# A change to a kernel

A Trainium2 kernel in raw Bass. Each change is traced through the code before it is run; then its result is given, and at the end why.

## The inputs

The reference program's inputs, by name, type and shape:

~~~text
x: float32 [16, 256, 256]
itok_B_0_6: int32 [16]
L0_cond_down_w: float32 [8, 256, 128]
L0_cond_down_b: float32 [8, 128]
L0_cond_up_w: float32 [8, 128, 256]
L0_cond_up_b: float32 [8, 256]
L0_cond_ln_g: float32 [8, 256]
L0_cond_ln_b: float32 [8, 256]
L0_ffn_gate_w: float32 [256, 8]
L0_ffn_gate_b: float32 [8]
L0_ffn_sh_w1: float32 [256, 1024]
L0_ffn_sh_b1: float32 [1024]
L0_ffn_sh_w2: float32 [1024, 256]
L0_ffn_sh_b2: float32 [256]
L0_ffn_ew1: float32 [8, 256, 1024]
L0_ffn_eb1: float32 [8, 1024]
L0_ffn_ew2: float32 [8, 1024, 256]
L0_ffn_eb2: float32 [8, 256]
~~~

## The kernel

This version passes the check below. Parts that the changes do not touch are left out, as marked.

~~~python
import itertools
from contextlib import ExitStack
import concourse.bass as bass
from concourse import mybir
F32 = mybir.dt.float32
F16 = mybir.dt.float16
I32 = mybir.dt.int32
U32 = mybir.dt.uint32
ALU = mybir.AluOpType
ACT = mybir.ActivationFunctionType
AX = mybir.AxisListType
B, S, D = 16, 256, 256
NE, I = 8, 1024
P = 128
NP = B // 2
TS = 256
NF = 2 * B * S // TS
NX = NF - 1 + NE
CAP = B * S + TS
ROWS = NE * CAP + TS
RH = 2 * D + 8
EXPMASK = 0x7F800000
TINY = 1e-30
NOWHERE = 1 << 20
NM = NE + 4
FIRST = -7
NS = 4 * NP
def base(p):
    return 7 * p // 2 + FIRST
def at(s, o):
    return [p for p in range(NP) if s - base(p) == o]
UNITS = [(NE, 0), (NE, 1)] + [(e, m) for e in range(NE) for m in range(2)]
NU = len(UNITS)
EARLY = 6
START = [-6, -2, 21, 23, 25, 27]
PACE = 8
def early(s, d):
    return [u for u in range(EARLY) if s == START[u] + d]
def late(n, c, d):
    return [u for u in range(EARLY, NU) if 4 * n + c - PACE * (u - EARLY) == d]
def adaln_moe(nc, x, xt, ids, wpack, vecs, gnb, gate_w, gate_b, w1, w2, b1, b2, out):
    ctx = ExitStack()
    with ctx:
        def sb(name, shape, dt):
            return ctx.enter_context(nc.sbuf_tensor(name, shape, dt))
        def sem(name):
            return ctx.enter_context(nc.semaphore(name))
        xs_d = nc.dram_tensor("xs_rows", (ROWS, RH // 2), I32, kind="Internal").ap()
        wreg = sb("wreg", [P, NE * 4096], F32)
        hf = sb("hf", [P, 4, 512], F32)
        hh = sb("hh", [P, 2, 4096], F16)
        hl = sb("hl", [P, 2, 4096], F16)
        stage = sb("stage", [P, 2, 2048], F32)
        xT16 = sb("xT16", [P, 3, 2048], F16)
        b2w = sb("b2w", [P, 2, 2, D], F32)
        b2t = sb("b2t", [P, 3, D], F32)
        b2s = sb("b2s", [P, D], F32)
        prm = sb("prm", [P, NE + 1, 16], F32)
        prme = sb("prme", [P, 3, 16], F32)
        ident = sb("ident", [P, P], F32)
        b1t = sb("b1t", [P, NE + 1, 8], F32)
        mxa = sb("mxa", [P, NM], F32)
        sm = sb("sm", [P, 20], F32)
        xgm = sb("xgm", [P, 6, 2, 4], F32)
        wsel = sb("wsel", [P, 4, 3, 2], F32)
        etab = sb("etab", [1, 4 * NX + NE], I32)
        we = wreg[:, :].bitcast(F16)
        weu = we.rearrange("p (e m h n) -> p e m h n", e=NE, m=2, h=2)
        wsh = weu[:, NE - 1, :, :, :]
        def carve(first, end, *sizes):
            ends = list(itertools.accumulate(sizes, initial=first))
            assert ends[-1] <= end, (ends[-1], end)
            return [wreg[:, a:a + n] for a, n in zip(ends, sizes)]
        SLOT = [4096 * i for i in range(NE + 1)]
# ... lines 75 to 99 left out
        MQ = MQ_.rearrange("p (r i q e) -> p r i q e", r=2, q=2, e=NE)
        PQ = PQ_.rearrange("p (i q e) -> p i q e", q=2, e=NE)
# ... lines 102 to 111 left out
        H = [ctx.enter_context(nc.psum_tensor(f"H{i}", [P, 512], F32)) for i in range(4)]
        Y = [ctx.enter_context(nc.psum_tensor(f"Y{i}", [P, 512], F32)) for i in range(2)]
        U = ctx.enter_context(nc.psum_tensor("U", [P, 512], F32))
        Z = ctx.enter_context(nc.psum_tensor("Z", [P, 512], F32))
        XS, XI, XM = sm[:, 0:1], sm[:, 1:2], sm[:, 2:3]
        HI_, TMP, WI, HB = sm[:, 3:4], sm[:, 4:5], sm[:, 5:6], sm[:, 6:7]
        XN, GM, TMP2 = sm[:, 7:8], sm[:, 8:9], sm[:, 9:10]
        small_max = sm[0:NM, 10:11]
        GS, GI, LS = sm[:, 11:12], sm[:, 14:15], sm[:, 15:16]
        M = H[3]
        LG = M[:, 0:64].rearrange("p (i n) -> p i n", i=4)
        RANK = M[:, 64:96].rearrange("p (i e) -> p i e", e=NE)
        COUNT = M[:, 96:104]
        def bound(u):
            return (M if u < 2 else U)[:, 0:P]
        def part(u):
            return sm[:, 16 + u % 2:17 + u % 2]
        def scale_of(u):
            return sm[:, 12 + u % 2:13 + u % 2]
        def unit_dst(u):
            ex, m = UNITS[u]
            return wsh[:, m, :, :] if ex == NE else weu[:, ex, m, :, :]
        def xT16_of(p):
            return xT16[:, p % 3, :].rearrange("p (a t) -> p a t", a=4)
        def xTe_of(n):
            return xT16[:, (0, 0, 2)[n % 3], (n % 3 == 1) * 1024:(n % 3 == 1) * 1024 + 1024].rearrange("p (a t) -> p a t", a=4)
# ... lines 138 to 140 left out
        def yo_of(n):
            return (hhw, hlw)[n % 2]
        def acc_of(b):
            return acc[:, b // 2 % 6, 2 * (b % 2):2 * (b % 2) + 2, :]
        def yb_of(b):
            return yb[:, b // 2 % 2, b % 2, :]
        def bc(ap, shape):
            return ap.broadcast_to(shape)
# ... lines 149 to 167 left out
        v_lo, v_acc, v_scale, v_low, v_ptab, v_etab = (sem("v_" + n) for n in ("lo", "acc", "scale", "low", "ptab", "etab"))
# ... lines 169 to 173 left out
        def scattered(eng):
            for i in range(3):
                eng.wait_ge(d_row[i], 16 * 8 * len(range(i, NP, 3)))
        def stored(eng):
            for i in range(6):
                eng.wait_ge(d_out[i], 32 * len(range(i, NP, 6)))
        def stage_source(u):
            ex, m = UNITS[u]
            dst = stage[:, u % 2, :]
            if m == 0:
                return w1[ex].rearrange("(k p) n -> p k n", p=P), dst.rearrange("p (k n) -> p k n", k=2)
            return w2[ex].rearrange("(k p) n -> p k n", p=P), dst.rearrange("p (k n) -> p k n", k=8)
        def sync_program(sp):
            def load_x(b):
                if b >= 12:
                    sp.wait_ge(d_out[b // 2 % 6], 32)
                sp.dma_start(acc_of(b), x[b].rearrange("(j p) d -> p j d", p=P)).then_inc(d_x[b % 12], 16)
            def load_xT(b):
                if b >= 3:
                    sp.wait_ge(p_z, b - 2)
                sp.dma_start(xT[:, b % 3, :], xt[b].rearrange("p k n -> p (k n)")).then_inc(d_xT[b % 3], 16)
            def load_adapter(b):
                if b >= 3:
                    sp.wait_ge(p_up, b - 2)
                    sp.wait_ge(q_xb, b - 2)
                r = sp.value_load(idt[0:1, b:b + 1], min_val=0, max_val=NE - 1)
                sp.dma_start(wpk[:, b % 3, :], wpack[bass.ds(r, 1), :, :].rearrange("a p n -> p (a n)")).then_inc(d_wp[b % 3], 16)
                sp.dma_start(ups[:, b % 3, :], vecs[bass.ds(r, 1), 0:D].broadcast_to([P, D])).then_inc(d_up[b % 3], 16)
            def load_gb(b):
                if b >= 4:
                    sp.wait_ge(q_xn, b - 3)
                r = sp.value_load(idt[0:1, b:b + 1], min_val=0, max_val=NE - 1)
                sp.dma_start(gbs[:, b % 4, :, :].rearrange("p q d -> p (q d)"), vecs[bass.ds(r, 1), D:3 * D].broadcast_to([P, 2 * D])).then_inc(d_gb[b % 4], 16)
            def turn_rows(p):
                sp.wait_ge(v_xl, p + 1)
                if p >= 3:
                    sp.wait_ge(p_h, 8 * (p - 2))
                    sp.wait_ge(p_lg, p - 2)
                for i in range(4):
                    sp.dma_start_transpose(xT16_of(p)[:, :, i * P:(i + 1) * P], xr[:, p % 3, i, 0:2 * D]).then_inc(d_tr[p % 3], 16)
            def load_stage(u):
                if u >= 2:
                    sp.wait_ge(v_low, u - 1)
                src, dst = stage_source(u)
                sp.dma_start(dst, src).then_inc(d_st[u % 2], 16)
            def store_out(b):
                sp.wait_ge(v_acc, b + 1)
                sp.dma_start(out[b].rearrange("(j p) d -> p j d", p=P), acc_of(b)).then_inc(d_out[b // 2 % 6], 16)
            def pad(e):
                r = sp.value_load(etab[0:1, 4 * NX + e:4 * NX + e + 1], min_val=0, max_val=ROWS - TS)
                sp.dma_start(xs_d[bass.ds(r, TS), :].rearrange("(j p) n -> p j n", p=P), zpad[:, :, :].bitcast(I32)).then_inc(d_pad, 16)
            def load_rows(n):
                if n == 0:
                    scattered(sp)
                    sp.wait_ge(d_pad, 16 * (NE + 1))
                if n < 3:
                    sp.wait_ge(p_h, 8 * (NP - 1))
                    sp.wait_ge(p_lg, NP - 1)
                else:
                    sp.wait_ge(pe_h, 4 * (n - 2))
                r = sp.value_load(etab[0:1, NX + n:NX + n + 1], min_val=0, max_val=ROWS - TS)
                sp.dma_start_transpose(xTe_of(n), xs_d[bass.ds(r, TS), 0:D].bitcast(F16)).then_inc(d_xe[n % 3], 16)
                if n >= 6:
                    sp.wait_ge(d_add, 32 * (n - 5))
                sp.dma_start(xgm[:, n % 6, :, :], xs_d[bass.ds(r, TS), D:RH // 2].bitcast(F32).rearrange("(j p) d -> p j d", p=P)).then_inc(d_me[n % 6], 16)
                if n >= 3:
                    sp.wait_ge(q_b2, 3 * (n - 2))
                e = sp.value_load(etab[0:1, n:n + 1], min_val=0, max_val=NE - 1)
                sp.dma_start(b2t[:, n % 3, :], b2[bass.ds(e, 1), :].broadcast_to([P, D])).then_inc(d_b2[n % 3], 16)
            sp.dma_start(idt[:, :], ids.rearrange("(a b) -> a b", a=1)).then_inc(d_ids, 16)
            load_xT(0)
            sp.wait_ge(d_ids, 16)
            load_adapter(0)
            load_x(0)
            load_xT(1)
            load_adapter(1)
            load_x(1)
            load_gb(0)
            load_gb(1)
            load_xT(2)
            load_adapter(2)
            load_x(2)
            load_x(3)
            for s in range(FIRST, NS):
                for p in at(s, 6):
                    turn_rows(p)
                for p in at(s, -2):
                    if p >= 2:
                        load_x(2 * p)
                        load_x(2 * p + 1)
                for p in at(s, -1):
                    if p >= 1:
                        load_xT(2 * p + 1)
                        load_gb(2 * p)
                        load_gb(2 * p + 1)
                        load_adapter(2 * p + 1)
                for p in at(s, 0):
                    if p + 1 < NP:
                        load_xT(2 * p + 2) if p else None
                for p in at(s, 2):
                    if 2 * p + 4 <= 2 * NP and p + 1 < NP and p:
                        load_adapter(2 * p + 2)
                if s >= 6 and s % 2 == 0:
                    store_out((s - 6) // 2)
                for u in range(2, EARLY):
                    if s == START[u] - 2:
                        load_stage(u)
                if s == 0:
                    sp.wait_ge(v_zpad, 1)
                    sp.dma_start(xs_d[NE * CAP:ROWS, :].rearrange("(j p) n -> p j n", p=P), zpad[:, :, :].bitcast(I32)).then_inc(d_pad, 16)
                    sp.dma_start(b2s[:, :], b2[NE:NE + 1, :].broadcast_to([P, D])).then_inc(d_b2s, 16)
                if s == 26:
                    sp.wait_ge(v_ptab, 1)
                    for e in range(NE):
                        pad(e)
                if s == 27:
                    sp.wait_ge(v_etab, 1)
                if s == 30:
                    for n in range(2):
                        load_rows(n)
            load_stage(EARLY)
            for b in range(B - 3, B):
                store_out(b)
            for n in range(NX + 1):
                if n + 2 < NX:
                    load_rows(n + 2)
                for c in range(4):
                    for u in late(n, c, -8):
                        load_stage(u)
            sp.wait_ge(d_add, 32 * NX)
        def gpsimd_program(pool):
            pool.memset(ident[:, :], 0.0).then_inc(q_set, 1)
            pool.memset(ones[:, :], 1.0).then_inc(q_set, 1)
            pool.memset(onesf[:, :], 1.0).then_inc(q_set, 1)
            pool.memset(half[:, :], -0.5).then_inc(q_set, 1)
            pool.wait_ge(q_set, 4)
            pool.affine_select(out=ident[:, :], in_=ident[:, :], compare_op=ALU.not_equal, fill=1.0, base=0,
                               pattern=[[-1, P]], channel_multiplier=1).then_inc(q_ident, 1)
            pool.affine_select(out=tri[:, :], in_=ones[:, :], compare_op=ALU.is_gt, fill=0.0, base=0,
                               pattern=[[1, P]], channel_multiplier=-1).then_inc(q_tri, 1)
            pool.iota(t3_[:, 0:NX].bitcast(I32), pattern=[[1, NX]], base=0, channel_multiplier=0).then_inc(q_iota, 1)
            def xb(b):
                pool.wait_ge(d_up[b % 3], 16 * (b // 3 + 1))
                pool.wait_ge(d_x[b % 12], 16 * (b // 12 + 1))
                if b >= 4:
                    pool.wait_ge(v_xl, b // 2 - 1)
                    pool.wait_ge(q_acc, b - 3)
                    pool.wait_ge(a_xh, b // 2 - 1)
                pool.tensor_tensor(yb_of(b).rearrange("p (j d) -> p j d", j=2), acc_of(b),
                                   bc(ups[:, b % 3, :].unsqueeze(1), [P, 2, D]), ALU.add).then_inc(q_xb, 1)
            def root(p):
                pool.wait_ge(v_var, p + 1)
                pool.tensor_tensor(rs[:, p % 2, 1, :], rs[:, p % 2, 0, :], half[:, :], ALU.pow).then_inc(q_root, 1)
            def rows(b):
                pool.wait_ge(v_t, b + 1)
                y = yb_of(b).rearrange("p (j d) -> p j d", j=2)
                pool.tensor_tensor(y, y, bc(gbs[:, b % 4, 1:2, :], [P, 2, D]), ALU.add).then_inc(q_xn, 1)
            def residual(b):
                pool.wait_ge(q_xn, b + 1)
                pool.tensor_tensor(acc_of(b), acc_of(b), yb_of(b).rearrange("p (j d) -> p j d", j=2), ALU.add).then_inc(q_acc, 1)
            def tokens(p):
                if p >= 3:
                    pool.wait_ge(d_row[p % 3], 16 * 8 * (p // 3))
                pool.iota(xr[:, p % 3, :, 2 * D + 6:RH].bitcast(I32), pattern=[[P, 4], [0, 1]], base=512 * p, channel_multiplier=1).then_inc(q_tok, 1)
            def scatter(p, i):
                pool.wait_ge(v_pos, p + 1)
                pool.wait_ge(v_meta, p + 1)
                pool.wait_ge(v_xl, p + 1)
                pool.wait_ge(q_tok, p + 1)
                for q in range(2):
                    pool.indirect_dma_start(xs_d, bass.IndirectOffsetOnAxis(pos[:, p % 3, i, q:q + 1], 0), xr[:, p % 3, i, :].bitcast(I32), None).then_inc(d_row[p % 3], 16)
            for s in range(FIRST, NS):
                for p in at(s, 10):
                    scatter(p, 2)
                    scatter(p, 3)
                for p in at(s, 3):
                    root(p)
                for p in at(s, 5):
                    rows(2 * p)
                    rows(2 * p + 1)
                for p in at(s, 0):
                    xb(2 * p)
                for p in at(s, 1):
                    xb(2 * p + 1)
                for p in at(s, 6):
                    residual(2 * p)
                    residual(2 * p + 1)
                    tokens(p)
                for p in at(s, 9):
                    scatter(p, 0)
                    scatter(p, 1)
            def weigh_bias(n):
                pool.wait_ge(v_sel, n + 1)
                pool.wait_ge(d_b2[n % 3], 16 * (n // 3 + 1))
                if n >= 2:
                    pool.wait_ge(v_yo, n - 1)
                for j in range(2):
                    pool.tensor_scalar(b2w[:, n % 2, j, :], b2t[:, n % 3, :], wsel[:, n % 4, 0, j:j + 1], None, ALU.mult).then_inc(q_b2, 1)
                pool.wait_ge(q_b2, 3 * n + 2)
                pool.wait_ge(ae_b2, 2 * n + 2)
                pool.tensor_tensor(b2w[:, n % 2, :, :], b2w[:, n % 2, :, :], b2f[:, :, :], ALU.add).then_inc(q_b2, 1)
            def add_rows(n):
                pool.wait_ge(v_yo, n + 1)
                if n:
                    pool.wait_ge(d_add, 32 * n)
                for j in range(2):
                    pool.indirect_dma_start(out_rows, bass.IndirectOffsetOnAxis(xgm[:, n % 6, j, 3:4].bitcast(I32), 0), yo_of(n)[:, j, :],
                                            None, bounds_check=B * S - 1, oob_is_err=False, compute_op=ALU.add).then_inc(d_add, 16)
            weigh_bias(0)
            stored(pool)
            for n in range(1, NX):
                weigh_bias(n)
                add_rows(n - 1)
            add_rows(NX - 1)
        def scalar_program(act):
            def load_shared(m):
                src, dst = stage_source(m)
                act.dma_start(dst, src).then_inc(d_st[m], 16)
            for dst, src in ((gnb_t[:, :], gnb.rearrange("t e (a c) -> (t e a) c", c=32)),
                             (b1t[:, :, :], b1),
                             (gw[:, :, :], gate_w.rearrange("(k p) e -> p k e", p=P)),
                             (gb[:, :], gate_b.rearrange("(a e) -> a e", a=1).broadcast_to([P, NE]))):
                act.dma_start(dst, src, allow_slow_non_contiguous=True).then_inc(d_small, 16)
            load_shared(0)
            def relu(b):
                act.wait_ge(p_z, b + 1)
                if b >= 2:
                    act.wait_ge(p_up, b - 1)
                act.activation(zT[:, b % 2, :], Z[:, 0:256], ACT.Relu, bias=wpk[:, b % 3, 512:513]).then_inc(a_z, 1)
            def norm(p):
                act.wait_ge(v_rs, p + 1)
                r = rs[:, p % 2, :, :]
                for i in range(4):
                    y = yb[:, p % 2, i // 2, i % 2 * D:(i % 2 + 1) * D]
                    act.activation(y, y, ACT.Identity, bias=r[:, 5, i:i + 1], scale=r[:, 4, i:i + 1]).then_inc(a_n, 1)
            def high_rows(p):
                act.wait_ge(q_xn, 2 * p + 2)
                act.wait_ge(v_xs, 1)
                if p >= 3:
                    act.wait_ge(d_row[p % 3], 16 * 8 * (p // 3))
                    act.wait_ge(d_tr[p % 3], 16 * 4 * (p // 3))
                act.activation(xr[:, p % 3, :, 0:D], yb[:, p % 2, :, :].rearrange("p b (j d) -> p (b j) d", j=2), ACT.Copy, scale=XS).then_inc(a_xh, 1)
            def exps(p):
                act.wait_ge(v_sc, p + 1)
                act.activation(EX[:, p % 2, :, :], EX[:, p % 2, :, :], ACT.Exp).then_inc(a_ex, 1)
            def unit_out_free(u):
                ex, m = UNITS[u]
                if m == 0 and ex == 2:
                    act.wait_ge(v_xl, NP)
                    act.wait_ge(q_acc, B)
                    act.wait_ge(p_up, B)
                    act.wait_ge(v_etab, 1)
                    act.wait_ge(d_pad, 16 * (NE + 1))
                    scattered(act)
                if m == 0 and ex == 4:
                    stored(act)
                if m == 0 and ex == NE - 1:
                    act.wait_ge(p_y, B)
            def unit_sums(u):
                unit_out_free(u)
                act.wait_ge(d_st[u % 2], 16 * (u // 2 + 1))
                if u >= 2:
                    act.wait_ge(p_sum, u - 1)
                act.activation(unit_dst(u)[:, 0, :], stage[:, u % 2, :], ACT.Abs, accum_out=part(u)).then_inc(a_sum, 1)
            def unit_high(u):
                act.wait_ge(a_sum, u + 1)
                act.wait_ge(v_scale, u + 1)
                act.activation(unit_dst(u)[:, 0, :], stage[:, u % 2, :], ACT.Copy, scale=scale_of(u)).then_inc(a_high, 1)
            def gelu(t, c):
                g = 8 * t + c
                pr = prm[:, NE, :]
                act.wait_ge(p_h, g + 1)
                act.wait_ge(v_scale, 1)
                if g >= 4:
                    act.wait_ge(v_lo, (g - 4) // 2 + 1)
                act.activation(hf[:, g % 4, :], H[g % 3][:, :], ACT.Gelu_apprx_tanh, bias=pr[:, c:c + 1], scale=pr[:, 8:9]).then_inc(a_g, 1)
            def high_h(t, q):
                pr = prm[:, NE, :]
                g = 8 * t + 2 * q
                act.wait_ge(a_g, g + 2)
                if t >= 2:
                    act.wait_ge(p_y, 2 * (t - 1))
                act.activation(hh[:, t % 2, q * 1024:(q + 1) * 1024], hf[:, g % 4:g % 4 + 2, :].rearrange("p a n -> p (a n)"), ACT.Copy, scale=pr[:, 9:10]).then_inc(a_hh, 1)
            for s in range(FIRST, NS):
                t, q = s // 4, s % 4
                if s >= 0:
                    gelu(t, 2 * q)
                    gelu(t, 2 * q + 1)
                    high_h(t, q)
                for p in at(s, 5):
                    high_rows(p)
                for p in at(s, 8):
                    exps(p)
                for p in at(s, 4):
                    norm(p)
                for p in at(s, 0):
                    relu(2 * p)
                for p in at(s, 1):
                    relu(2 * p + 1)
                for u in early(s, 3):
                    unit_high(u)
                if s == FIRST + 1:
                    load_shared(1)
                for u in early(s, 0):
                    unit_sums(u)
            def gelu_tile(n, c):
                pr = prme[:, n % 3, :]
                act.wait_ge(pe_h, 4 * n + c + 1)
                if c == 0:
                    if n >= 3:
                        act.wait_ge(v_yo, n - 2)
                    e = act.value_load(etab[0:1, n:n + 1], min_val=0, max_val=NE - 1)
                    act.activation(pr[:, 0:12], prm[:, bass.ds(e, 1), 0:12].rearrange("p a n -> p (a n)"), ACT.Copy).then_inc(ae_prm, 1)
                    act.wait_ge(ae_prm, n + 1)
                if n:
                    act.wait_ge(ve_lo, 4 * (n - 1) + c + 1)
                else:
                    act.wait_ge(v_lo, 4 * NP)
                for half in range(2):
                    ch = 2 * c + half
                    act.activation(hf[:, c, half * 256:(half + 1) * 256], H[c][:, half * 256:(half + 1) * 256],
                                   ACT.Gelu_apprx_tanh, bias=pr[:, ch:ch + 1], scale=pr[:, 8:9]).then_inc(ae_g, 1)
            def first_bias(n):
                act.wait_ge(v_sel, n + 1)
                if n:
                    act.wait_ge(q_b2, 3 * n)
                else:
                    act.wait_ge(d_b2s, 16)
                for j in range(2):
                    act.activation(b2f[:, j, :], b2s[:, :], ACT.Copy, scale=wsel[:, n % 4, 2, j:j + 1]).then_inc(ae_b2, 1)
            for n in range(NX):
                for c in range(4):
                    gelu_tile(n, c)
                    if c == 1 and n:
                        first_bias(n - 1)
                    for u in late(n, c, 4):
                        unit_high(u)
                    for u in late(n, c, 0):
                        unit_sums(u)
            first_bias(NX - 1)
        def vector_program(dve):
            own = itertools.count(1)
            def pow2(src, inverse, scale, tmp=TMP):
                dve.tensor_scalar(tmp.bitcast(I32), src.bitcast(I32), EXPMASK, None, ALU.bitwise_and).then_inc(v_own, 1)
                dve.wait_ge(v_own, next(own))
                dve.tensor_scalar(inverse, tmp, TINY, 2.0 ** -14, ALU.max, ALU.mult).then_inc(v_own, 1)
                dve.wait_ge(v_own, next(own))
                return dve.reciprocal(scale, inverse)
# ... lines 522 to 528 left out
            dve.wait_ge(d_small, 64)
            dve.tensor_reduce(mxs[:, 0:NE + 1], b1t[:, :, :], AX.X, ALU.max, apply_absolute_value=True).then_inc(v_own, 1)
            next(own)
            dve.tensor_reduce(mxs[:, NE + 3:NE + 4], gw[:, :, :], AX.XY, ALU.max, apply_absolute_value=True).then_inc(v_own, 1)
            next(own)
            dve.tensor_reduce(mxs[0:64, NE + 1:NE + 2], gnb_t[0:64, :], AX.X, ALU.max, apply_absolute_value=True).then_inc(v_own, 1)
            dve.wait_ge(v_own, next(own))
            dve.tensor_reduce(mxs[64:128, NE + 2:NE + 3], gnb_t[64:128, :], AX.X, ALU.max, apply_absolute_value=True).then_inc(v_mxs, 1)
            dve.tensor_copy(prm[:, :, 0:8], b1t[:, :, :]).then_inc(v_own, 1)
            next(own)
# ... lines 539 to 543 left out
            dve.wait_ge(p_mxr, 1)
            dve.tensor_reduce(small_max, U[0:NM, 0:P], AX.X, ALU.max).then_inc(v_own, 1)
            dve.wait_ge(v_own, next(own))
            dve.tensor_scalar(mxd[0:NM, :], ident[0:NM, 0:NM], small_max, None, ALU.mult).then_inc(v_mxd, 1)
            dve.wait_ge(p_mxb, 1)
            dve.tensor_copy(mxa[:, :], U[:, 128:128 + NM]).then_inc(v_own, 1)
# ... lines 550 to 555 left out
            def gate_halves():
                pow2(mxa[:, NE + 3:NE + 4], GI, GS, TMP2).then_inc(v_own, 1)
                dve.wait_ge(v_own, next(own))
                dve.tensor_scalar(LS, GI, XI, None, ALU.mult).then_inc(v_own, 1)
                next(own)
                dve.tensor_scalar(gwh[:, :, 0:NE], gw[:, :, :], GS, None, ALU.mult).then_inc(v_own, 1)
                dve.wait_ge(v_own, next(own))
                dve.scalar_tensor_tensor(gwh[:, :, NE:2 * NE], gw[:, :, :], GS, gwh[:, :, 0:NE], ALU.mult, ALU.subtract).then_inc(v_gate, 1)
            def constants():
                dve.tensor_scalar(base16[:, :, :], bc(k_iota[0:1, 0:NE].unsqueeze(1), [1, 4, NE]), float(CAP), None, ALU.mult).then_inc(v_own, 1)
                next(own)
                dve.tensor_scalar(e_iota[0:1, :], k_iota[0:1, 0:NE], float(CAP), None, ALU.mult).then_inc(v_own, 1)
                next(own)
                dve.tensor_scalar(j_iota[0:1, :], k_iota[0:1, 0:16], float(TS), None, ALU.mult).then_inc(v_own, 1)
                dve.wait_ge(v_own, next(own))
                dve.tensor_tensor(ltri, bc(k_iota[0:1, 0:NE].unsqueeze(2), [1, NE, NE]), bc(k_iota[0:1, 0:NE].unsqueeze(1), [1, NE, NE]),
                                  ALU.is_ge).then_inc(v_const, 1)
            def unit_scale(u):
                ex, m = UNITS[u]
                pr = prm[:, ex, :]
                dve.wait_ge(p_sum, u + 1)
                dve.tensor_reduce(GM, bound(u), AX.X, ALU.max).then_inc(v_own, 1)
                dve.wait_ge(v_own, next(own))
                pow2(GM, WI, scale_of(u)).then_inc(v_own, 1)
                dve.wait_ge(v_own, next(own))
                if m == 0:
                    dve.tensor_scalar(pr[:, 8:9], WI, XI, None, ALU.mult).then_inc(v_own, 1)
                    next(own)
                    dve.tensor_scalar(HB, GM, XN, mxa[:, ex:ex + 1], ALU.mult, ALU.add).then_inc(v_own, 1)
                    dve.wait_ge(v_own, next(own))
                    pow2(HB, HI_, pr[:, 9:10], TMP2).then_inc(v_scale, 1)
                else:
                    dve.tensor_scalar(pr[:, 10:11], WI, HI_, None, ALU.mult).then_inc(v_scale, 1)
                dve.wait_ge(v_scale, u + 1)
            def unit_low(u):
                dve.wait_ge(a_high, u + 1)
                dve.scalar_tensor_tensor(unit_dst(u)[:, 1, :], stage[:, u % 2, :], scale_of(u), unit_dst(u)[:, 0, :],
                                         ALU.mult, ALU.subtract).then_inc(v_low, 1)
            def statistics(b):
                dve.wait_ge(p_up, b + 1)
                dve.wait_ge(q_xb, b + 1)
                y = yb_of(b)
                dve.tensor_tensor(y, U[:, :], y, ALU.add).then_inc(v_y, 1)
                dve.wait_ge(v_y, b + 1)
                for j in range(2):
                    dve.bn_stats(st[:, 2 * (b % 2) + j, :], y[:, j * D:(j + 1) * D]).then_inc(v_own, 1)
                    n = next(own)
                dve.wait_ge(v_own, n)
                for j in range(2):
                    dve.bn_aggr(mv[:, b // 2 % 2, 2 * (b % 2) + j, :], st[:, 2 * (b % 2) + j, :]).then_inc(v_own, 1)
                    n = next(own)
                return n
            def variances(p, n):
                dve.wait_ge(v_own, n)
                dve.tensor_scalar(rs[:, p % 2, 0, :], mv[:, p % 2, :, 1], 1e-5, None, ALU.add).then_inc(v_var, 1)
            def roots(p):
                m, r = mv[:, p % 2, :, :], rs[:, p % 2, :, :]
                dve.wait_ge(q_root, p + 1)
                dve.scalar_tensor_tensor(r[:, 2, :], r[:, 1, :], -0.5, r[:, 0, :], ALU.mult, ALU.mult).then_inc(v_own, 1)
                dve.wait_ge(v_own, next(own))
                dve.tensor_tensor(r[:, 3, :], r[:, 2, :], r[:, 1, :], ALU.mult).then_inc(v_own, 1)
                dve.wait_ge(v_own, next(own))
                dve.scalar_tensor_tensor(r[:, 4, :], r[:, 3, :], 1.5, r[:, 1, :], ALU.add, ALU.mult).then_inc(v_own, 1)
                dve.wait_ge(v_own, next(own))
                dve.scalar_tensor_tensor(r[:, 5, :], m[:, :, 0], -1.0, r[:, 4, :], ALU.mult, ALU.mult).then_inc(v_rs, 1)
            def gain(b):
                dve.wait_ge(a_n, 2 * b + 2)
                dve.wait_ge(d_gb[b % 4], 16 * (b // 4 + 1))
                y = yb_of(b).rearrange("p (j d) -> p j d", j=2)
                dve.tensor_tensor(y, y, bc(gbs[:, b % 4, 0:1, :], [P, 2, D]), ALU.mult).then_inc(v_t, 1)
            def low_rows(p):
                dve.wait_ge(a_xh, p + 1)
                dve.scalar_tensor_tensor(xr[:, p % 3, :, D:2 * D], yb[:, p % 2, :, :].rearrange("p b (j d) -> p (b j) d", j=2), XS,
                                         xr[:, p % 3, :, 0:D], ALU.mult, ALU.subtract).then_inc(v_xl, 1)
            def choose(p):
                r = p % 2
                L = Lg[:, r, :, :]
# ... lines 633 to 637 left out
                for i in range(4):
                    dve.max(MX[:, r, i, :], L[:, i, :]).then_inc(v_own, 1)
                    n = next(own)
                dve.wait_ge(v_own, n)
# ... lines 642 to 657 left out
            def place(p):
                r = p % 2
                dve.wait_ge(p_rank, p + 1)
                dve.tensor_tensor(PQ, MQ[:, r, :, :, :], bc(RANK.unsqueeze(2), [P, 4, 2, NE]), ALU.mult).then_inc(v_own, 1)
                dve.wait_ge(v_own, next(own))
                if p >= 3:
                    dve.wait_ge(d_row[p % 3], 16 * 8 * (p // 3))
                with nc.allow_low_precision("positions"):
                    dve.reduce_sum(pos[:, p % 3, :, :], PQ, AX.X).then_inc(v_pos, 1)
            def weigh(p):
                r = p % 2
                m = xr[:, p % 3, :, 2 * D:RH].bitcast(F32)
                dve.wait_ge(a_ex, p + 1)
                dve.reduce_sum(rw[:, 0, :], EX[:, r, :, :], AX.X).then_inc(v_own, 1)
                dve.wait_ge(v_own, next(own))
                dve.reciprocal(rw[:, 1, :], rw[:, 0, :]).then_inc(v_own, 1)
                dve.wait_ge(v_own, next(own))
                dve.tensor_tensor(rw[:, 2, :], EX[:, r, :, 1], rw[:, 1, :], ALU.mult).then_inc(v_own, 1)
                dve.wait_ge(v_own, next(own))
                dve.scalar_tensor_tensor(rw[:, 3, :], rw[:, 1, :], 1e-9, rw[:, 2, :], ALU.add, ALU.add).then_inc(v_own, 1)
                dve.wait_ge(v_own, next(own))
                dve.reciprocal(rw[:, 4, :], rw[:, 3, :]).then_inc(v_own, 1)
                next(own)
                dve.tensor_tensor(rw[:, 5, :], rw[:, 1, :], rw[:, 2, :], ALU.subtract).then_inc(v_own, 1)
                dve.wait_ge(v_own, next(own))
                if p >= 3:
                    dve.wait_ge(d_row[p % 3], 16 * 8 * (p // 3))
                dve.tensor_tensor(m[:, :, 0], rw[:, 5, :], rw[:, 4, :], ALU.mult).then_inc(v_own, 1)
                next(own)
                dve.tensor_tensor(m[:, :, 1], rw[:, 2, :], rw[:, 4, :], ALU.mult).then_inc(v_own, 1)
                dve.wait_ge(v_own, next(own))
                dve.tensor_copy(m[:, :, 2], ix8[:, r, :, 0]).then_inc(v_meta, 1)
            def tables():
                dve.wait_ge(p_cnt, 1)
                dve.wait_ge(v_const, 1)
                cnt, tiles, cum, delta, n8 = (t0[:, k, :] for k in range(5))
                dve.tensor_copy(cnt, COUNT[0:1, :]).then_inc(v_own, 1)
                dve.wait_ge(v_own, next(own))
                dve.tensor_tensor(etab[0:1, 4 * NX:], cnt, e_iota[0:1, :], ALU.add).then_inc(v_ptab, 1)
                dve.tensor_tensor(ge, bc(cnt.unsqueeze(2), [1, NE, 16]), bc(j_iota[0:1, :].unsqueeze(1), [1, NE, 16]), ALU.is_gt).then_inc(v_own, 1)
                dve.wait_ge(v_own, next(own))
                dve.reduce_sum(tiles, ge, AX.X).then_inc(v_own, 1)
                dve.wait_ge(v_own, next(own))
                dve.tensor_tensor(ltri, ltri, bc(tiles.unsqueeze(1), [1, NE, NE]), ALU.mult).then_inc(v_own, 1)
                next(own)
                dve.tensor_scalar(delta, tiles, -float(TS), float(CAP), ALU.mult, ALU.add).then_inc(v_own, 1)
                dve.wait_ge(v_own, next(own))
                dve.reduce_sum(cum, ltri, AX.X).then_inc(v_own, 1)
                dve.wait_ge(v_own, next(own))
                shp = [1, NX, NE]
                dve.tensor_tensor(tg, bc(k_iota[0:1, :].unsqueeze(2), shp), bc(cum.unsqueeze(1), shp), ALU.is_ge).then_inc(v_own, 1)
                dve.wait_ge(v_own, next(own))
                dve.reduce_sum(t3[:, 0, :], tg, AX.X).then_inc(v_own, 1)
                dve.wait_ge(v_own, next(own))
                dve.tensor_tensor(tg, tg, bc(delta.unsqueeze(1), shp), ALU.mult).then_inc(v_own, 1)
                next(own)
                dve.tensor_scalar(etab[0:1, 0:NX], t3[:, 0, :], float(NE - 1), None, ALU.min).then_inc(v_own, 1)
                dve.wait_ge(v_own, next(own))
                dve.reduce_sum(t3[:, 1, :], tg, AX.X).then_inc(v_own, 1)
                next(own)
                dve.tensor_scalar(etab[0:1, 2 * NX:3 * NX], t3[:, 0, :], float(NE - 1), 8192.0, ALU.min, ALU.mult).then_inc(v_own, 1)
                dve.wait_ge(v_own, next(own))
                dve.scalar_tensor_tensor(t3[:, 1, :], k_iota[0:1, :], float(TS), t3[:, 1, :], ALU.mult, ALU.add).then_inc(v_own, 1)
                next(own)
                dve.tensor_scalar(t3[:, 0, :], t3[:, 0, :], float(NE - 1), 2.0, ALU.min, ALU.mult).then_inc(v_own, 1)
                dve.wait_ge(v_own, next(own))
                dve.tensor_scalar(etab[0:1, 3 * NX:4 * NX], t3[:, 0, :], 4.0, None, ALU.add).then_inc(v_own, 1)
                dve.wait_ge(v_own, next(own))
                dve.tensor_scalar(etab[0:1, NX:2 * NX], t3[:, 1, :], float(NE * CAP), None, ALU.min).then_inc(v_etab, 1)
            def low_h(t, q):
                pr = prm[:, NE, :]
                g = 8 * t + 2 * q
                dve.wait_ge(a_hh, 4 * t + q + 1)
                if t >= 2:
                    dve.wait_ge(p_y, 2 * (t - 1))
                dve.scalar_tensor_tensor(hl[:, t % 2, q * 1024:(q + 1) * 1024], hf[:, g % 4:g % 4 + 2, :].rearrange("p a n -> p (a n)"), pr[:, 9:10],
                                         hh[:, t % 2, q * 1024:(q + 1) * 1024], ALU.mult, ALU.subtract).then_inc(v_lo, 1)
            def shared_rows(b):
                pr = prm[:, NE, :]
                dve.wait_ge(p_y, b + 1)
                dve.wait_ge(q_acc, b + 1)
                a = acc_of(b).rearrange("p j d -> p (j d)")
                dve.scalar_tensor_tensor(a, Y[b % 2][:, :], pr[:, 10:11], a, ALU.mult, ALU.add).then_inc(v_acc, 1)
            for s in range(FIRST, NS):
                t, q = s // 4, s % 4
                if s >= 6 and s % 2 == 0:
                    shared_rows((s - 6) // 2)
                for p in at(s, 6):
                    low_rows(p)
                for p in at(s, 4):
                    roots(p)
                for p in at(s, 5):
                    gain(2 * p)
                    gain(2 * p + 1)
                for p in at(s, 9):
                    place(p)
                    weigh(p)
                for p in at(s, 8):
                    choose(p)
                for p in at(s, 2):
                    statistics(2 * p)
                for p in at(s, 3):
                    variances(p, statistics(2 * p + 1))
                if s == 27:
                    tables()
                if s == -1:
                    gate_halves()
                    constants()
                for u in early(s, 4):
                    unit_low(u)
                for u in early(s, 2):
                    unit_scale(u)
                if s >= 0:
                    low_h(t, q)
            def split_h(n, c):
                pr = prme[:, n % 3, :]
                dst = slice(c * 512, (c + 1) * 512)
                if n >= 2:
                    dve.wait_ge(pe_y, n - 1)
                else:
                    dve.wait_ge(p_y, B - 2 + 2 * n)
                dve.wait_ge(ae_g, 8 * n + 2 * c + 2)
                dve.tensor_scalar(hh[:, n % 2, dst], hf[:, c, :], pr[:, 9:10], None, ALU.mult).then_inc(v_own, 1)
                dve.wait_ge(v_own, next(own))
                dve.scalar_tensor_tensor(hl[:, n % 2, dst], hf[:, c, :], pr[:, 9:10], hh[:, n % 2, dst],
                                         ALU.mult, ALU.subtract).then_inc(ve_lo, 1)
            def select(n):
                pr, w, m = prme[:, n % 3, :], wsel[:, n % 4, :, :], xgm[:, n % 6, :, :]
                dve.wait_ge(d_me[n % 6], 16 * (n // 6 + 1))
                dve.wait_ge(ae_prm, n + 1)
                if n >= 4:
                    dve.wait_ge(q_b2, 3 * (n - 3))
                    dve.wait_ge(v_yo, n - 3)
                dve.tensor_scalar(w[:, 2, :], m[:, :, 2], pr[:, 11:12], None, ALU.is_equal).then_inc(v_own, 1)
                next(own)
                dve.scalar_tensor_tensor(w[:, 0, :], m[:, :, 2], pr[:, 11:12], m[:, :, 0], ALU.is_equal, ALU.mult).then_inc(v_own, 1)
                dve.wait_ge(v_own, next(own))
                dve.tensor_tensor(w[:, 0, :], w[:, 0, :], m[:, :, 1], ALU.add).then_inc(v_sel, 1)
                dve.wait_ge(v_sel, n + 1)
                dve.tensor_scalar(w[:, 1, :], w[:, 0, :], pr[:, 10:11], None, ALU.mult).then_inc(v_own, 1)
                dve.wait_ge(v_own, next(own))
            def evacuate(n):
                dve.wait_ge(pe_y, n + 1)
                dve.wait_ge(q_b2, 3 * n + 3)
                if n >= 2:
                    dve.wait_ge(d_add, 32 * (n - 1))
                for j in range(2):
                    t = dve.scalar_tensor_tensor(yo_of(n)[:, j, :], Y[n % 2][:, j * D:(j + 1) * D], wsel[:, n % 4, 1, j:j + 1],
                                                 b2w[:, n % 2, j, :], ALU.mult, ALU.add)
                t.then_inc(v_yo, 1)
            for n in range(NX + 1):
                if n < NX:
                    for c in range(4):
# ... lines 811 to 813 left out
                        for u in late(n, c, 4):
                            unit_scale(u)
                        if n == 0 and c == 0:
                            shared_rows(B - 3)
                        if n == 0 and c == 3:
                            shared_rows(B - 2)
                            shared_rows(B - 1)
# ... lines 821 to 823 left out
        def tensor_program(pe):
# ... lines 825 to 830 left out
            def unit_bound(u):
                pe.wait_ge(a_sum, u + 1)
                if u:
                    pe.wait_ge(v_scale, u)
                if u == 2:
                    pe.wait_ge(v_y, B)
                pe.matmul(bound(u), part(u).broadcast_to([P, P]), ident[:, :], start=True, stop=True).then_inc(p_sum, 1)
            def down(b):
                pe.wait_ge(d_wp[b % 3], 16 * (b // 3 + 1))
                pe.wait_ge(d_xT[b % 3], 16 * (b // 3 + 1))
                if b:
                    pe.wait_ge(a_z, b)
                for k in range(2):
                    t = pe.matmul(Z[:, 0:256], wpk[:, b % 3, k * P:(k + 1) * P], xT[:, b % 3, k * 256:(k + 1) * 256],
                                  start=k == 0, stop=k == 1)
                t.then_inc(p_z, 1)
            def up(b):
                pe.wait_ge(a_z, b + 1)
                if b:
                    pe.wait_ge(v_y, b)
                else:
                    pe.wait_ge(v_xs, 1)
                for j in range(2):
                    t = pe.matmul(U[:, j * D:(j + 1) * D], zT[:, b % 2, j * P:(j + 1) * P], wpk[:, b % 3, 256:512], start=True, stop=True)
                t.then_inc(p_up, 1)
            def logits(p):
                pe.wait_ge(d_tr[p % 3], 16 * 4 * (p // 3 + 1))
                pe.wait_ge(v_gate, 1)
                if p:
                    pe.wait_ge(v_pos, p)
                else:
                    pe.wait_ge(v_scale, 2)
                xp = xT16_of(p)
                for i in range(4):
                    for k in range(2):
                        pe.matmul(LG[:, i, :], xp[:, k, i * P:(i + 1) * P], gwh[:, k, 0:2 * NE], start=k == 0, stop=False, skip_group_check=True)
                    for k in range(2):
                        t = pe.matmul(LG[:, i, 0:NE], xp[:, 2 + k, i * P:(i + 1) * P], gwh[:, k, 0:NE], start=False, stop=k == 1, skip_group_check=True)
                t.then_inc(p_lg, 1)
            def rank(p):
                r = p % 2
                pe.wait_ge(v_M, p + 1)
                pe.wait_ge(v_const, 1)
                pe.wait_ge(v_L, p + 1)
                if p == 0:
                    pe.wait_ge(q_tri, 1)
                pe.matmul(RANK, ones[0:1, :], base16, start=True, stop=False)
                pe.matmul(RANK, tri[:, :], Mp[:, r, 3:7, :], start=False, stop=False)
                for k in range(3):
                    pe.matmul(RANK, ones[:, :], Mp[:, r, k:k + 4, :], start=False, stop=False)
                t = pe.matmul(RANK, ones[:, :], bc(Mp[:, r, 7:8, :], [P, 4, NE]), start=False, stop=True)
                t.then_inc(p_rank, 1)
            def total():
                pe.wait_ge(v_pos, NP)
                pe.matmul(COUNT, ones[:, :], Mp[:, NP % 2, 7, :], start=True, stop=True).then_inc(p_cnt, 1)
            def gemm1(t, c):
                g = 8 * t + c
                if c == 0:
                    pe.wait_ge(d_tr[t % 3], 16 * 4 * (t // 3 + 1))
                    if t == 0:
                        pe.wait_ge(v_low, 1)
                if g >= 3:
                    pe.wait_ge(a_g, g - 2)
                xp = xT16_of(t)
                for n, (k, h, a) in enumerate((k, h, a) for k in range(2) for h, a in ((0, 0), (0, 2), (1, 0))):
                    m = pe.matmul(H[g % 3][:, :], wsh[:, 0, h, k * 1024 + c * P:k * 1024 + c * P + P], xp[:, a + k, :], start=n == 0, stop=n == 5)
                m.then_inc(p_h, 1)
            def gemm2(t, j):
                pe.wait_ge(v_lo, 4 * t + 4)
                b = 2 * t + j // 2
                if j % 2 == 0 and b >= 2:
                    pe.wait_ge(v_acc, b - 1)
                if t == 0 and j == 0:
                    pe.wait_ge(v_low, 2)
                for c in range(8):
                    for n, (hx, h) in enumerate(((hh, 0), (hh, 1), (hl, 0))):
                        m = pe.matmul(Y[b % 2][:, j % 2 * D:(j % 2 + 1) * D], hx[:, t % 2, c * 512 + j * P:c * 512 + (j + 1) * P],
                                      wsh[:, 1, h, c * D:(c + 1) * D], start=c == 0 and n == 0, stop=c == 7 and n == 2)
                if j % 2:
                    m.then_inc(p_y, 1)
            for s in range(FIRST, NS):
                t, q = s // 4, s % 4
                if s >= 0:
                    gemm1(t, 2 * q)
                    gemm1(t, 2 * q + 1)
                for p in at(s, 8):
                    rank(p)
                for p in at(s, 7):
                    logits(p)
                for p in at(s, 1):
                    up(2 * p)
                    down(2 * p + 1)
                for p in at(s, 2):
                    up(2 * p + 1)
                for p in at(s, 0):
                    down(2 * p)
                for u in early(s, 1):
                    unit_bound(u)
                if s == 26:
                    total()
                if s >= 4:
                    gemm2(t - 1, q)
            def expert_gemm1(n, e):
                pe.wait_ge(d_xe[n % 3], 16 * (n // 3 + 1))
                xp = xTe_of(n)
                for c in range(4):
                    if n:
                        pe.wait_ge(ae_g, 8 * (n - 1) + 2 * c + 2)
                    else:
                        pe.wait_ge(a_g, 8 * NP)
                    for half in range(2):
                        col = (2 * c + half) * P
                        for i, (k, h, a) in enumerate((k, h, a) for k in range(2) for h, a in ((0, 0), (0, 2), (1, 0))):
                            m = pe.matmul(H[c][:, half * 256:(half + 1) * 256], we[:, bass.ds(e + h * 2048 + k * 1024 + col, P)],
                                          xp[:, a + k, :], start=i == 0, stop=i == 5)
                    m.then_inc(pe_h, 1)
                    for u in late(n, c, 3):
                        unit_bound(u)
            def expert_gemm2(n, e):
                pe.wait_ge(ve_lo, 4 * n + 4)
                if n >= 2:
                    pe.wait_ge(v_yo, n - 1)
                else:
                    pe.wait_ge(v_acc, B - 1 + n)
                for j in range(2):
                    for c in range(8):
                        for i, (hx, h) in enumerate(((hh, 0), (hh, 1), (hl, 0))):
                            m = pe.matmul(Y[n % 2][:, j * D:(j + 1) * D], hx[:, n % 2, c * 256 + j * P:c * 256 + (j + 1) * P],
                                          we[:, bass.ds(e + 4096 + h * 2048 + c * D, D)], start=c == 0 and i == 0, stop=c == 7 and i == 2)
                m.then_inc(pe_y, 1)
            pe.wait_ge(v_etab, 1)
            slot = None
            for n in range(NX + 1):
                before = slot
                if n < NX:
                    ready = pe.value_load(etab[0:1, 3 * NX + n:3 * NX + n + 1], min_val=4, max_val=2 * NE + 2)
                    slot = pe.value_load(etab[0:1, 2 * NX + n:2 * NX + n + 1], min_val=0, max_val=8192 * (NE - 1))
                    pe.wait_ge(v_low, ready)
                    expert_gemm1(n, slot)
                if n == 0:
                    for j in range(4):
                        gemm2(NP - 1, j)
                else:
                    expert_gemm2(n - 1, before)
        block = ctx.enter_context(nc.Block())
# ... lines 976 to 980 left out
def kernel(**inputs):
# ... lines 982 to 986 left out
    lay = {
        "x": g["x"],
        "xt": g["x"].reshape(B, S, 2, P).transpose(0, 3, 2, 1),
        "ids": g["itok_B_0_6"],
        "wpack": np.concatenate([wd[:, 0:P, :], wd[:, P:2 * P, :], wu, g["L0_cond_down_b"][:, :, None]], axis=2),
        "vecs": np.concatenate([g["L0_cond_up_b"], g["L0_cond_ln_g"], g["L0_cond_ln_b"]], axis=1),
        "gnb": np.stack([g["L0_cond_ln_g"], g["L0_cond_ln_b"]]),
        "gate_w": g["L0_ffn_gate_w"],
        "gate_b": g["L0_ffn_gate_b"],
        "w1": np.concatenate([g["L0_ffn_ew1"], g["L0_ffn_sh_w1"][None]]),
        "w2": np.concatenate([g["L0_ffn_ew2"], g["L0_ffn_sh_w2"][None]]),
        "b1": np.concatenate([g["L0_ffn_eb1"], g["L0_ffn_sh_b1"][None]]).reshape(NE + 1, I // P, P).transpose(2, 0, 1),
        "b2": np.concatenate([g["L0_ffn_eb2"], g["L0_ffn_sh_b2"][None]]),
    }
    nc = bacc.Bacc("TRN2", target_bir_lowering=False, num_devices=1)
    arrays, args = {}, []
    for name, a in lay.items():
        arrays[f"in_{name}"] = np.ascontiguousarray(a)
        args.append(nc.dram_tensor(f"in_{name}", a.shape, mybir.dt.from_np(a.dtype), kind="ExternalInput").ap())
    args.append(nc.dram_tensor("out_y", (B, S, D), F32, kind="ExternalOutput").ap())
# ... lines 1007 to 1010 left out
~~~

## The check

Each version is built for the chip and then run in the instruction-level simulator with its race detector on. The run must end, and the outputs must be finite and agree with the reference within bounds. A version can fail by a data race, a semaphore race, a deadlock, NaN or inf, wrong values, a read of memory that it has not written, or a refusal by the build. The simulator fills memory that was never written with NaN and refuses most reads of bytes that still belong to an earlier tile.

## Change 1, to the kernel above

~~~diff
--- before.py
+++ after.py
@@ -31,8 +31,8 @@
     return [p for p in range(NP) if s - base(p) == o]
 UNITS = [(NE, 0), (NE, 1)] + [(e, m) for e in range(NE) for m in range(2)]
 NU = len(UNITS)
-EARLY = 6
-START = [-6, -2, 21, 23, 25, 27]
+EARLY = 4
+START = [-6, -2, 24, 27]
 PACE = 8
 def early(s, d):
     return [u for u in range(EARLY) if s == START[u] + d]
@@ -255,28 +255,23 @@
             load_x(2)
             load_x(3)
             for s in range(FIRST, NS):
-                for p in at(s, 6):
-                    turn_rows(p)
                 for p in at(s, -2):
                     if p >= 2:
                         load_x(2 * p)
                         load_x(2 * p + 1)
+                    for b in range(max(3, 2 * p), 2 * p + 2):
+                        load_xT(b)
+                        load_adapter(b)
                 for p in at(s, -1):
-                    if p >= 1:
-                        load_xT(2 * p + 1)
+                    if p:
                         load_gb(2 * p)
                         load_gb(2 * p + 1)
-                        load_adapter(2 * p + 1)
-                for p in at(s, 0):
-                    if p + 1 < NP:
-                        load_xT(2 * p + 2) if p else None
-                for p in at(s, 2):
-                    if 2 * p + 4 <= 2 * NP and p + 1 < NP and p:
-                        load_adapter(2 * p + 2)
+                for p in at(s, 6):
+                    turn_rows(p)
                 if s >= 6 and s % 2 == 0:
                     store_out((s - 6) // 2)
                 for u in range(2, EARLY):
-                    if s == START[u] - 2:
+                    if s == START[u] - 1:
                         load_stage(u)
                 if s == 0:
                     sp.wait_ge(v_zpad, 1)
@@ -292,6 +287,7 @@
                     for n in range(2):
                         load_rows(n)
             load_stage(EARLY)
+            load_stage(EARLY + 1)
             for b in range(B - 3, B):
                 store_out(b)
             for n in range(NX + 1):
@@ -343,7 +339,7 @@
                 for q in range(2):
                     pool.indirect_dma_start(xs_d, bass.IndirectOffsetOnAxis(pos[:, p % 3, i, q:q + 1], 0), xr[:, p % 3, i, :].bitcast(I32), None).then_inc(d_row[p % 3], 16)
             for s in range(FIRST, NS):
-                for p in at(s, 10):
+                for p in at(s, 11):
                     scatter(p, 2)
                     scatter(p, 3)
                 for p in at(s, 3):
@@ -359,7 +355,7 @@
                     residual(2 * p)
                     residual(2 * p + 1)
                     tokens(p)
-                for p in at(s, 9):
+                for p in at(s, 10):
                     scatter(p, 0)
                     scatter(p, 1)
             def weigh_bias(n):
@@ -460,16 +456,16 @@
                     gelu(t, 2 * q)
                     gelu(t, 2 * q + 1)
                     high_h(t, q)
+                for p in at(s, 0):
+                    relu(2 * p)
+                for p in at(s, 1):
+                    relu(2 * p + 1)
                 for p in at(s, 5):
                     high_rows(p)
                 for p in at(s, 8):
                     exps(p)
                 for p in at(s, 4):
                     norm(p)
-                for p in at(s, 0):
-                    relu(2 * p)
-                for p in at(s, 1):
-                    relu(2 * p + 1)
                 for u in early(s, 3):
                     unit_high(u)
                 if s == FIRST + 1:
@@ -749,7 +745,7 @@
                 for p in at(s, 5):
                     gain(2 * p)
                     gain(2 * p + 1)
-                for p in at(s, 9):
+                for p in at(s, 10):
                     place(p)
                     weigh(p)
                 for p in at(s, 8):
@@ -758,12 +754,12 @@
                     statistics(2 * p)
                 for p in at(s, 3):
                     variances(p, statistics(2 * p + 1))
-                if s == 27:
+                if s == 28:
                     tables()
                 if s == -1:
                     gate_halves()
                     constants()
-                for u in early(s, 4):
+                for u in early(s, 4 if s < 4 else 3):
                     unit_low(u)
                 for u in early(s, 2):
                     unit_scale(u)
@@ -913,7 +909,7 @@
                 if s >= 0:
                     gemm1(t, 2 * q)
                     gemm1(t, 2 * q + 1)
-                for p in at(s, 8):
+                for p in at(s, 9):
                     rank(p)
                 for p in at(s, 7):
                     logits(p)
@@ -924,9 +920,9 @@
                     up(2 * p + 1)
                 for p in at(s, 0):
                     down(2 * p)
-                for u in early(s, 1):
+                for u in early(s, 1 if s < 4 else 2):
                     unit_bound(u)
-                if s == 26:
+                if s == 28:
                     total()
                 if s >= 4:
                     gemm2(t - 1, q)
~~~

### Trace

1. The diff in order.
- `EARLY` 6 to 4, `START` to [-6, -2, 24, 27]: units 4 and 5 become late units. Touches `early`, `late`, `stage`, `d_st`.
- Sync: `load_xT` and `load_adapter` move to offset -2; `turn_rows` moves behind them; early stage loads move to START-1.
- Sync: `load_stage(EARLY + 1)` is added after `load_stage(EARLY)`: `stage[:, 1]`, `d_st[1]`.
- Pool: scatters move from 9/10 to 10/11.
- Scalar: the `relu` calls move before `high_rows`.
- Vector: `place`/`weigh` at 10, `tables` at 28, `unit_low` of later early units at 3.
- Tensor: `rank` at 9, `unit_bound` of later early units at 2, `total` at 28.

2. Bases: base(p) = -7, -4, 0, 3, 7, 10, 14, 17. Can the adapter loads block? For p=1, s=-6 gives b=3: `p_z` 1 comes from down(0) at -7, `p_up` 1 from up(0) at -6, `q_xb` 1 at -7. For p=2, s=-2 gives b=4 and 5: b=5 needs `p_z` 3 (down(2) at -4), `p_up` 3 (up(2) at -3) and `q_xb` 3 (Pool at -4). For p=7, s=15, b=15: `p_up` 13 is up(12) at 15. That up needs d_wp for b=12, loaded at s=12. No cycle. Coverage: b=0..2 are preloaded, b=3..15 each appear once. `load_x(12)` at s=12 needs stores 0 and 1 (s=6, 8); `load_x(14)` at s=15 needs stores 2 and 3 (s=10, 12). Closed.

3. `turn_rows` behind those loads: at s=-1, p=0. The loads before it on the queue wait only on down, up and xb work that precedes the turned rows. At s=13, p=4 is preceded by loads of p=6 at 12, whose waits are up(10) at 11. Closed.

4. `relu` earlier on ScalarE: `relu(b)` needs `p_z` b+1 and `p_up` b-1. For p=2 at s=0, down(4) sits in PE step 0 behind gemm1(0,0) and gemm1(0,1), which need d_tr of p=0 and `v_low` 1, both earlier. At s=8, relu(9) needs down(9) in PE step 8; the PE's earlier logits (p=2 at 7) do not need later ScalarE work. Closed.

5. Routing shift. rank(p) is at base+9, place(p) at base+10, logits(p+1) at base(p)+10 or +11, waiting `v_pos` p+1. With the gap of 3, logits(p+1) and place(p) share a step, but place needs only rank(p), one step earlier. choose(p+1) follows at +11 at the soonest, after place(p) and weigh(p). Scatter waits on `v_pos`, `v_meta`, `v_xl` and `q_tok`. Last trip p=7: rank 26, place 27, scatter 27 and 28, below NS=32. `total` at 28 waits `v_pos` 8; `tables` at 28 waits `p_cnt`. Sync stands at s=26 for `v_ptab`; what DVE needs up to 28 from sync was issued before: `turn_rows(7)` at 23, `load_stage(2)` at 23, and `load_stage(3)` at 26, placed above the wait. The body of choose is partly left out; nothing in it moves relative to its inputs.

6. Units 2 and 3. Sums at 24 and 27, bounds at 26 and 29, scales at 26 and 29, highs at 27 and 30, lows at 27 and 30. Each later stage waits on `a_sum`, `p_sum`, `v_scale` or `a_high`. The bound of unit 2 waits `v_y` 16, met by statistics(15) at 20. `load_stage(3)` waits `v_low` 2, met at s=2. Closed.

7. Late units and the PE wait `v_low >= ready`. Unit 5 has sums at 4n+c=8, bound at 11, scale and high at 12, which is n=3, c=0. So expert 1 must not start before tile 4, which needs more than 768 rows for expert 0; the mean is 8192/8=1024. The same margin repeats, expert e at tile 4e or later. The counts depend on data and the `unit_low` line of the late loop is left out. Possible deadlock, not certain. The last unit 17 ends near 4n+c=108, n=27, below NX=39.

8. Stage loads after the loop. Does each late unit load once? Old code: `load_stage(6)` explicit, then `late(n, c, -8)` at n=0, c=0 solves 0-8(u-6)=-8, u=7. New code: `load_stage(4)` and `load_stage(5)` explicit; the loop line `for u in late(n, c, -8): load_stage(u)` is unchanged. At n=0, c=0: 0-8(u-4)=-8, u=5. Unit 5 is loaded a second time. At 4n+c=8, u=6, and at 16, u=7.

9. What orders the two loads of unit 5? Both write `stage[:, 1, :]`, both wait only `v_low >= 4`. Between them sync waits for `v_acc` 14, 15 and 16, and for what `load_rows(2)` needs: `p_h`, `p_lg`. DVE produces `v_acc` 16 in its tile 0, c=3; nothing there waits on `d_st[1]` at 48, whose first waiter is `unit_sums(5)` on ScalarE at n=2, c=0. So no wait covers the first DMA before the second is issued. The Trainium skill's DMA page states that two DMAs on one queue are not ordered in their writes and that only the completion semaphore orders them. Two unordered writes to the same bytes.

10. Readers. `d_st[1]` runs 16 (unit 1), 32 (unit 3), 48 and 64 (unit 5 twice). `unit_sums(5)` waits 16*(5//2+1)=48 and reads `stage[:, 1]`. Nothing makes it wait for 64, so the second write is unordered with the read of `unit_sums(5)`.

11. Further on, `unit_sums(7)` waits 16*4=64, already reached by the duplicate. Load 7 is issued at sync n=4 behind `v_low` 6, the sums come at n=6: again a write against an unordered read, with stale weights of unit 5 possible. The identical bytes of the first duplicate hide nothing from a race detector.

12. Weighing. The duplicate load is unconditional and independent of the counts. It is met during the first expert tiles, before the possible starvation of step 7 at tile 3. Its first form is two accesses to `stage[:, 1, :]` that nothing orders. The forecast is a data race.

Verdict before the run: it fails with a data race (chance of passing: 4 in 100).

### Result

The version failed with a data race.

~~~text
RaceCondition: Single-core race (core 0)
WRITE(stage) without proper synchronization with prior op WRITE(stage) that updates d_st1 to 48, but this WRITE only waited on d_st1 >= 32. Both are SDMA packets (numbered per (queue, engine) ring, over the whole run, in the order their producers registered them): prior is packets on HWDGE queue of SP (qSPDynamicHW) engines 0,1,2,3,4,5,6,7,8,9,10,11,12,13,14,15 (#145 on engine 0); current is packets on HWDGE queue of SP (qSPDynamicHW) engines 0,1,2,3,4,5,6,7,8,9,10,11,12,13,14,15 (#152 on engine 0): same ring (engine 0), but no packet from #145 up to (not including) #152 carries DMB or WB, and [cut]
Prior Instruction I-979 :  SP DMACopy wait:S[v_low]>=4 out=[dt.float32@stage_set+2048:[[4096, 128], [256, 8], [1, 256]]] in=[dt.float32@in_w2_set+262144:[[256, 128], [32768, 8], [1, 256]]] queue=qSPDynamicHW mode=Copy oob_is_err=True cce_op=AluOpType.bypass single_packet=False ant_dge_precooked=True  update:S[d_st1]+=16
Current Instruction I-1024 :  SP DMACopy wait:S[v_low]>=4 out=[dt.float32@stage_set+2048:[[4096, 128], [256, 8], [1, 256]]] in=[dt.float32@in_w2_set+262144:[[256, 128], [32768, 8], [1, 256]]] queue=qSPDynamicHW mode=Copy oob_is_err=True cce_op=AluOpType.bypass single_packet=False ant_dge_precooked=True  update:S[d_st1]+=16
~~~

## Trying a fix

Steps 8 and 9 found it: I-979 and I-1024 are the two loads of unit 5, both behind `v_low` 4. The prior raises `d_st1` to 48; the current knows only 32. The message is cut. Removing `load_stage(EARLY + 1)` leaves the loop's `late(n, c, -8)` as the only issuer.

~~~diff
--- before.py
+++ after.py
@@ -288,5 +288,4 @@
                         load_rows(n)
             load_stage(EARLY)
-            load_stage(EARLY + 1)
             for b in range(B - 3, B):
                 store_out(b)
~~~

Unit 4 loads explicitly, and units 5 to 17 load once each at 4n+c = 8(u-5), behind `v_low` u-1. Then `d_st[1]` is 48 for unit 5 and 64 for unit 7, as `unit_sums` counts. The patch adds no wait. The remaining risk is step 7: expert 1 waits for `v_low` 6, so few rows for expert 0 would deadlock tile 3. The counts and the line calling `unit_low` are not printed, so this weighs noticeably. Chance of passing: 66 in 100.

The patched version passed the check.

The pass confirms that removing the duplicate load clears the race, and that this input does not deadlock at step 7's margin; the patched version was not run on a chip. The patch cures the fault and adds no wait. It gives up the prefetch of unit 5 ahead of `store_out` for the last three batches and `load_rows(2)`.

## Why change 1 failed

The Trainium skill's page "DMA: Bandwidth & Descriptors" gives the deciding rule: sharing a queue or an engine does not order two copies' writes; a wait for the first one's completion semaphore does. With `EARLY = 6`, unit 6 was explicit and the loop began at unit 7, so no unit came up twice.

A chip is exposed too: identical bytes hide the overwrite, but `unit_sums(7)` finds its count of 64 already reached and can read before its own load has landed. No run on a chip is shown.

The trace in hindsight. The forecast was right. Steps 8 and 9 decided it, and both hold against the code and the run.

Step 3 is false where it says the loads before `turn_rows(0)` "wait only on down, up and xb work". At s=-1 `load_gb(4)` and `load_gb(5)` also precede it, waiting for `q_xn` 1 and 2, from `rows` at s=-2. Its "whose waits are up(10)" also omits `d_out[0]` 32 and, at s=13, `q_xn` 9 and 10. All are met earlier, so no cycle follows.

Step 5 is false where it says that "place needs only rank(p)": from p=3 on, `place` also waits on `d_row[p % 3]` for the scatters of p-3. These stand at base(p)+1 at the latest, so no cycle follows.

Step 5 rests partly on the left-out body of `choose`, step 7 on the left-out late `unit_low`. The patched version keeps the margin of step 7 and ran to the end, which settles it for this input only. It lacks the count shift of steps 10 and 11.

To carry over. When a change moves the start of a software-pipelined load sequence, list the unit numbers issued by both the explicit prologue and the steady loop. A unit issued twice races on its buffer where nothing orders the second load after the first load's completion and its readers. Even where that order holds, it advances the completion semaphore that later readers wait on.
